# A change to a kernel

A Trainium2 kernel in raw Bass. Each change is traced through the code before it is run; then its result is given, and at the end why.

## The inputs

From the reference program:

~~~python
kernel_name = 'mk_conv_seq_d2_conv_nchw384_r4_236d52'
~~~

The reference program's inputs, by name, type and shape:

~~~text
x: float32 [32, 96, 16, 16]
L0_conv_qkv_w: float32 [96, 288]
L0_conv_qkv_b: float32 [288]
L0_conv_proj_w: float32 [96, 96]
L0_conv_proj_b: float32 [96]
L0_conv_rel_bias: float32 [225, 12]
L0_conv_norm1_g: float32 [96]
L0_conv_norm1_b: float32 [96]
L0_conv_norm2_g: float32 [96]
L0_conv_norm2_b: float32 [96]
L0_conv_fc1_w: float32 [96, 384]
L0_conv_fc1_b: float32 [384]
L0_conv_fc2_w: float32 [384, 96]
L0_conv_fc2_b: float32 [96]
L1_conv_ln_g: float32 [96, 16, 16]
L1_conv_ln_b: float32 [96, 16, 16]
L1_conv_wq_p: float32 [8, 12, 12]
L1_conv_bq_p: float32 [8, 12]
L1_conv_wq_d: float32 [96, 1, 3, 3]
L1_conv_bq_d: float32 [96]
L1_conv_wk_p: float32 [8, 12, 12]
L1_conv_bk_p: float32 [8, 12]
L1_conv_wk_d: float32 [96, 1, 3, 3]
L1_conv_bk_d: float32 [96]
L1_conv_wv_p: float32 [8, 12, 12]
L1_conv_bv_p: float32 [8, 12]
L1_conv_wv_d: float32 [96, 1, 3, 3]
L1_conv_bv_d: float32 [96]
L1_conv_alpha: float32 [8]
L1_conv_w_f: float32 [96, 96]
L1_conv_b_f: float32 [96]
~~~

## The kernel

This version passes the check below. Parts that the changes do not touch are left out, as marked.

~~~python
from contextlib import ExitStack
import numpy as np
import concourse.bass as bass
from concourse import mybir
ALU = mybir.AluOpType
ACT = mybir.ActivationFunctionType
AX_X = mybir.AxisListType.X
F32 = mybir.dt.float32
B, C, H, W = 32, 96, 16, 16
N = H * W
HEADS, HD = 12, 8
WS, SS = 8, 4
WN = WS * WS
GROUP = 4
NG = HEADS // GROUP
PAIRS = 2
HP = HEADS // 2
SC = HEADS * WN
VC = HD + 1
HID = 4 * C
HT = HID // 128
REL = 2 * WS - 1
NH2, HC = 8, 12
SET_HEADS = 3
SET = SET_HEADS * HC
SETS = -(-NH2 // SET_HEADS)
EPS = 1e-5
SCALE = HD ** -0.5
PADW = W + 2
SIDE = 3
TAPS = SIDE * SIDE
STACK = SIDE * SET + SIDE + 1
ROWS = H * PADW
CHUNK = 2 * N
BLOCKED = -1e30
def need(engine, semaphore, count):
    if isinstance(count, int) and count <= 0:
        return
    engine.wait_ge(semaphore, count)
def image_loop(engine, step, tail=1):
    step(0, 0, 0)
    step(1, 0, 1)
    with engine.Fori(1, B // 2 - tail) as i:
        step(i * 2, i, 0)
        step(i * 2 + 1, i, 1)
    for half in range(B // 2 - tail, B // 2):
        step(half * 2, half, 0)
        step(half * 2 + 1, half, 1)
def past(t):
    return isinstance(t, int) and t >= B
def is_image(t, other):
    return isinstance(t, int) and t == other
def build(nc, a, debug=None):
    ctx = ExitStack()
    with ctx:
        def sb(name, shape, dt=F32):
            return ctx.enter_context(nc.sbuf_tensor(name, shape, dt))
        def sem(name):
            return ctx.enter_context(nc.semaphore(name))
        stream = sb("stream", [C, B * N])
        ident = sb("ident", [128, 128])
        center = sb("center", [C, C])
        average = sb("average", [C, C])
        w = {name: sb(name, shape) for name, shape in (
            ("fc1", [C, HID]), ("fc2", [128, HT, C]), ("fc1_b", [128, HT]), ("fc2_b", [C, 1]),
            ("norm2_g", [C, 1]), ("norm2_b", [C, 1]),
            ("ln_g", [C, N]), ("ln_b", [C, N]),
            ("point", [3 * SET, SETS, SET]), ("point_b", [3 * SET, SETS]),
            ("taps", [3 * SET, SETS, TAPS]), ("taps_b", [3 * SET, SETS]),
            ("final", [C, C]), ("final_b", [C, 1]), ("alpha", [C, 1]),
            ("block_mask", [C, C]))}
        weights_in = sem("weights_in")
        zeroed_points = sem("zeroed_points")
        with ExitStack() as p1:
            window_attention(nc, p1, a, sem, stream, ident, center, average, w, weights_in, zeroed_points)
        if debug == 1:
            dump(nc, sem, stream, a["out"])
            return
        mixed = sb("mixed", [C, B * N])
        stats = sb("stats", [C, B, 6])
        with ExitStack() as p2:
            mlp(nc, p2, sem, stream, mixed, stats, center, average, w)
        if debug == 2:
            dump(nc, sem, mixed, a["out"])
            return
        with ExitStack() as p3:
            channel_attention(nc, p3, sem, mixed, stats, ident, average, w, a["c_stack_ones"], a["out"])
# ... lines 88 to 91 left out
        def _(sp):
            for t in range(B):
                sp.dma_start(out[t].rearrange("c h w -> c (h w)"), stream[:, t * N:(t + 1) * N]).then_inc(done, 16)
            sp.wait_ge(done, 16 * B)
def grid(ap, width=W):
    return ap.rearrange("p (r c) -> p r c", c=width)
def windows(ap):
    return ap.rearrange("p (a w r c) -> p a w r c", a=2, w=2, r=WS)
def weight_loads(a, w):
    def column(name, k=0, n=C):
        return a[name][k * n:(k + 1) * n].rearrange("(c a) -> c a", a=1)
# ... lines 103 to 115 left out
    for k, n in enumerate("qkv"):
# ... lines 117 to 121 left out
        for name, flat in (("point_b", a[f"L1_conv_b{n}_p"].rearrange("h (c a) -> (h c) a", a=1)),
                           ("taps", a[f"L1_conv_w{n}_d"].rearrange("c a i j -> c (a i j)")),
                           ("taps_b", a[f"L1_conv_b{n}_d"].rearrange("(c a) -> c a", a=1))):
            for g in range(SETS):
                count = min(SET, C - g * SET)
                loads.append((w[name][k * SET:k * SET + count, g] if name == "taps" else
                              w[name][k * SET:k * SET + count, g:g + 1], flat[g * SET:g * SET + count]))
    loads += [(w["alpha"][h * HC:(h + 1) * HC, :],
               a["L1_conv_alpha"][h:h + 1].rearrange("(b a) -> b a", a=1).to_broadcast((HC, 1))) for h in range(NH2)]
    return loads
def window_attention(nc, ctx, a, sem, stream, ident, center, average, w_late, weights_in, zeroed_points):
    def sb(name, shape, dt=F32):
        return ctx.enter_context(nc.sbuf_tensor(name, shape, dt))
    def bank(name, count=1):
        return ctx.enter_context(nc.psum_tensor(name, [128, count, 512], F32))
    head_mask = sb("head_mask", [C, GROUP])
    shift_mask = sb("shift_mask", [128, PAIRS, WN])
    rel_rows = sb("rel_rows", [128, WN, HEADS])
    bias = sb("bias", [128, PAIRS, SC])
    w_in = sb("w_in", [C, 3 * C])
    w_qkv = sb("w_qkv", [C, 3 * C])
    w_proj = sb("w_proj", [C, C])
    cols = sb("cols", [C, 7])
    b_q = sb("b_q", [C, 1])
    b_k = sb("b_k", [C, 1])
    b_v = sb("b_v", [C, 1])
    b_kj = sb("b_kj", [C, GROUP])
    b_proj = sb("b_proj", [C, 1])
    x_in = sb("x_in", [C, 2, N])
    squares = sb("squares", [C, N])
    log_var = sb("log_var", [C, N])
    eps = sb("eps", [C, 1])
    rstd = sb("rstd", [C, N])
    normed = sb("normed", [C, 2 * PAIRS, 2, WN])
    q_sb = sb("q_sb", [C, N])
    k_blocks = sb("k_blocks", [C, GROUP, N])
    v_blocks = sb("v_blocks", [128, 2, PAIRS, HP + 2, 2, 2, VC])
    scores = sb("scores", [128, PAIRS, SC])
    peak = sb("peak", [128, PAIRS, HEADS])
    probs_t = sb("probs_t", [128, SC])
    recip = sb("recip", [128, HEADS])
    heads_out = sb("heads_out", [128, C])
    out_t = sb("out_t", [C, N])
    ps_scores = bank("ps_scores", NG)
    ps_probs = bank("ps_probs", 2)
    ps_out = bank("ps_out")
    ps_a = bank("ps_a")
    ps_b = bank("ps_b")
    centred = ps_a[0:C, 0, 0:N]
    ps_q = ps_a[0:C, 0, 0:N]
    ps_k = ps_a[0:C, 0, N:2 * N]
    ps_var = ps_b[0:C, 0, 0:N]
    ps_v = ps_b[:, 0, 0:2 * PAIRS * C].rearrange("p (w c) -> p w c", c=C)
    ps_proj = ps_b[0:C, 0, 0:N]
    ps_pv = ps_out[:, 0, 0:HP * 4 * VC].rearrange("p (q w e c) -> p q w e c", q=HP, w=2, e=2)
    ps_ot = ps_out[0:C, 0, 384:512]
    consts_in = sem("consts_in")
    rel_in = sem("rel_in")
    rel_dup = sem("rel_dup")
    set_up = sem("set_up")
    pe_set = sem("pe_set")
    zeroed = sem("zeroed")
    x_landed = [sem("x_landed0"), sem("x_landed1")]
    s = {n: sem(n) for n in (
        "rolled", "centred_ready", "squares_ready", "var_ready", "log_ready", "rstd_ready", "normed_ready",
        "qk_ready", "q_copied", "k_copied_act", "k_copied_dve", "v_ready", "v_copied",
        "scores_ready", "biased", "peak_ready", "shifted", "probs_ready", "turned", "turned_copied",
        "pv_ready", "recip_ready", "heads_ready", "ot_ready", "ot_copied", "proj_ready", "residual_done")}
    x = a["x"]
    block = ctx.enter_context(nc.Block())
    @block.sync
    def _(sp):
        for dst, src in (
            (ident[:, :], a["c_ident"]), (center[:, :], a["c_center"]), (average[:, :], a["c_average"]),
            (head_mask[:, :], a["c_head_mask"]), (shift_mask[:, :, :], a["c_shift_mask"]),
            (w_in[:, :], a["L0_conv_qkv_w"]), (w_proj[:, :], a["L0_conv_proj_w"]),
            (cols[:, 0:1], a["L0_conv_norm1_g"].rearrange("(c a) -> c a", a=1)),
            (cols[:, 1:2], a["L0_conv_norm1_b"].rearrange("(c a) -> c a", a=1)),
            *((cols[:, 2 + k:3 + k], a["L0_conv_qkv_b"][k * C:(k + 1) * C].rearrange("(c a) -> c a", a=1))
              for k in range(3)),
            (cols[:, 5:6], a["L0_conv_proj_b"].rearrange("(c a) -> c a", a=1)),
        ):
            sp.dma_start(dst, src).then_inc(consts_in, 16)
        late = weight_loads(a, w_late)
        def step(t, half, par):
            need(sp, s["rolled"], (t - 1) * 3)
            xt = x[bass.ds(t, 1)] if not isinstance(t, int) else x[t:t + 1]
            xt = xt.rearrange("a c h w -> c (a h w)")
            sp.dma_start(x_in[:, par, 0:N - SS * W], xt[:, SS * W:N]).then_inc(x_landed[par], 16)
            sp.dma_start(x_in[:, par, N - SS * W:N], xt[:, 0:SS * W]).then_inc(x_landed[par], 16)
        image_loop(sp, step)
        sp.wait_ge(zeroed_points, 4)
        for dst, src in late:
            sp.dma_start(dst, src).then_inc(weights_in, 16)
        sp.wait_ge(weights_in, 16 * len(late))
    @block.gpsimd
    def _(pool):
        nc.gpsimd.memset(w_late["point"][:, :, :], 0.0).then_inc(zeroed_points, 1)
        nc.gpsimd.memset(w_late["taps"][:, :, :], 0.0).then_inc(zeroed_points, 1)
        nc.gpsimd.memset(w_late["point_b"][:, :], 0.0).then_inc(zeroed_points, 1)
        nc.gpsimd.memset(w_late["taps_b"][:, :], 0.0).then_inc(zeroed_points, 1)
        nc.gpsimd.memset(v_blocks[:, :, :, :, :, :, :], 0.0).then_inc(zeroed, 1)
        nc.gpsimd.memset(eps[:, :], EPS).then_inc(zeroed, 1)
        pool.wait_ge(zeroed, 2)
        for e in range(2):
            for par in range(2):
                nc.gpsimd.memset(v_blocks[64 * e:64 * e + 64, par, :, :, :, e, HD:VC], 1.0).then_inc(zeroed, 1)
        def subtract_peak(t, p):
            u = t * 2 + p
            pool.wait_ge(s["peak_ready"], u + 1)
            sc = scores[:, p, :].rearrange("p (h m) -> p h m", m=WN)
            nc.gpsimd.tensor_tensor(sc, sc, peak[:, p, :].unsqueeze(2).to_broadcast((128, HEADS, WN)),
                                    ALU.subtract).then_inc(s["shifted"], 1)
        subtract_peak(0, 0)
        def step(t, half, par):
            subtract_peak(t, 1)
            if not is_image(t, B - 1):
                subtract_peak(t + 1, 0)
        image_loop(pool, step)
    @block.scalar
    def _(act):
        table = a["L0_conv_rel_bias"].rearrange("(r c) h -> r (c h)", c=REL)
        for y in range(WS):
            for x_at in range(WS):
                act.dma_start(rel_rows[y * WS + x_at:y * WS + x_at + 1, :, :].rearrange("p (r c) h -> p r (c h)", r=WS),
                              table[y:y + WS, x_at * HEADS:(x_at + WS) * HEADS].unsqueeze(0)).then_inc(rel_in, 16)
        act.wait_ge(rel_in, 16 * WN)
        act.dma_start(rel_rows[WN:128, :, :], rel_rows[0:WN, :, :]).then_inc(rel_dup, 16)
        def square(t):
            act.wait_ge(s["centred_ready"], t + 1)
            need(act, s["var_ready"], t)
            nc.scalar.activation(squares[:, :], centred, ACT.Square).then_inc(s["squares_ready"], 1)
        def inverse_deviation(t):
            act.wait_ge(s["var_ready"], t + 1)
            need(act, s["rstd_ready"], t)
            nc.scalar.activation(log_var[:, :], ps_var, ACT.Ln, bias=eps[:, 0:1]).then_inc(s["log_ready"], 1)
            act.wait_ge(s["log_ready"], t + 1)
            need(act, s["normed_ready"], t)
            nc.scalar.activation(rstd[:, :], log_var[:, :], ACT.Exp, scale=-0.5).then_inc(s["rstd_ready"], 1)
        def copy_q_k(t):
            act.wait_ge(s["qk_ready"], t + 1)
            need(act, s["scores_ready"], t * 2)
            nc.scalar.activation(q_sb[:, :], ps_q, ACT.Identity, bias=b_q[:, 0:1], scale=SCALE).then_inc(s["q_copied"], 1)
            for j in range(2):
                nc.scalar.activation(k_blocks[:, j, :], ps_k, ACT.Identity, bias=b_kj[:, j:j + 1],
                                     scale=head_mask[:, j:j + 1]).then_inc(s["k_copied_act"], 1)
        def exponent(t, p):
            act.wait_ge(s["shifted"], t * 2 + p + 1)
            nc.scalar.activation(scores[:, p, :], scores[:, p, :], ACT.Exp).then_inc(s["probs_ready"], 1)
        def copy_turned(t, p):
            u = t * 2 + p
            act.wait_ge(s["turned"], u + 1)
            need(act, s["pv_ready"], u)
            nc.scalar.copy(probs_t[:, :].rearrange("p (k c) -> p k c", k=2), ps_probs[:, :, 0:SC // 2]).then_inc(s["turned_copied"], 1)
        def copy_ot(t, p):
            act.wait_ge(s["ot_ready"], t * 2 + p + 1)
            need(act, s["proj_ready"], t)
            nc.scalar.copy(out_t[:, p * 2 * WN:(p + 1) * 2 * WN], ps_ot).then_inc(s["ot_copied"], 1)
        nc.scalar.preload_act_table_set("natural_log_exp_and_others")
        act.wait_ge(zeroed, 6)
        act.wait_ge(set_up, 7)
        square(0)
        inverse_deviation(0)
        copy_q_k(0)
        exponent(0, 0)
        def step(t, half, par):
            last = is_image(t, B - 1)
            if not last:
                square(t + 1)
            if not is_image(t, 0):
                copy_ot(t - 1, 1)
            copy_turned(t, 0)
            if not last:
                inverse_deviation(t + 1)
            exponent(t, 1)
            if not last:
                copy_q_k(t + 1)
            copy_ot(t, 0)
            copy_turned(t, 1)
            if not last:
                exponent(t + 1, 0)
        image_loop(act, step)
        copy_ot(B - 1, 1)
    @block.vector
    def _(dve):
        def fold(k):
            dve.wait_ge(set_up, k)
        dve.wait_ge(consts_in, 16 * 13)
        nc.vector.tensor_scalar(w_qkv[:, :], w_in[:, :], cols[:, 0:1], None, ALU.mult).then_inc(set_up, 1)
        dve.wait_ge(pe_set, 3)
        nc.vector.tensor_tensor(b_q[:, :], ps_a[0:C, 0, 0:1], cols[:, 2:3], ALU.add).then_inc(set_up, 1)
        nc.vector.tensor_tensor(b_k[:, :], ps_a[0:C, 0, 1:2], cols[:, 3:4], ALU.add).then_inc(set_up, 1)
        nc.vector.tensor_tensor(b_v[:, :], ps_a[0:C, 0, 2:3], cols[:, 4:5], ALU.add).then_inc(set_up, 1)
        fold(3)
        nc.vector.tensor_scalar(b_q[:, :], b_q[:, :], SCALE, None, ALU.mult).then_inc(set_up, 1)
# ... lines 317 to 320 left out
        for p in range(PAIRS):
            nc.vector.tensor_tensor(bias[:, p, :].rearrange("p (h m) -> p h m", m=WN),
                                    rel_rows[:, ::-1, :].rearrange("p m h -> p h m"),
                                    shift_mask[:, p, :].unsqueeze(1).to_broadcast((128, HEADS, WN)),
                                    ALU.add).then_inc(set_up, 1)
        dve.wait_ge(zeroed, 6)
        def roll(t, half, par):
            dve.wait_ge(x_landed[par], (half + 1) * 32)
            src = grid(x_in[:, par, :])
            dst = windows(stream[:, bass.ds(t * N, N)])
            for w, c0, n, at in ((0, 0, WS, SS), (1, 0, SS, WS + SS), (1, SS, SS, 0)):
                nc.vector.tensor_copy(dst[:, :, w, :, c0:c0 + n],
                                      src[:, :, at:at + n].rearrange("p (a r) c -> p a r c", a=2)).then_inc(s["rolled"], 1)
        def normalise(t):
            dve.wait_ge(s["rstd_ready"], t + 1)
            need(dve, s["v_ready"], t)
            def twice(ap):
                return ap.rearrange("p (w m) -> p w m", m=WN).unsqueeze(2).to_broadcast((C, 2 * PAIRS, 2, WN))
            nc.vector.tensor_tensor(normed[:, :, :, :], twice(centred), twice(rstd[:, :]),
                                    ALU.mult).then_inc(s["normed_ready"], 1)
        def copy_k(t):
            dve.wait_ge(s["qk_ready"], t + 1)
            dve.wait_ge(s["k_copied_act"], (t + 1) * 2)
            need(dve, s["scores_ready"], t * 2)
            for j in range(2, GROUP):
                nc.vector.tensor_scalar(k_blocks[:, j, :], ps_k, b_k[:, 0:1], head_mask[:, j:j + 1],
                                        ALU.add, ALU.mult).then_inc(s["k_copied_dve"], 1)
        def copy_v(t, par):
            dve.wait_ge(s["v_ready"], t + 1)
            need(dve, s["pv_ready"], (t - 1) * 2)
            for e in range(2):
                src = ps_v[64 * e:64 * e + 64].rearrange("p w (q e d) -> p w q e d", q=HP, e=2)
                for p in range(PAIRS):
                    nc.vector.tensor_copy(v_blocks[64 * e:64 * e + 64, par, p, 0:HP, :, e, 0:HD],
                                          src[:, 2 * p:2 * p + 2, :, e, :].rearrange("p w q d -> p q w d")).then_inc(s["v_copied"], 1)
        def add_bias(t, p):
            u = t * 2 + p
            dve.wait_ge(s["scores_ready"], u + 1)
            need(dve, s["turned"], u - 1)
            nc.vector.tensor_tensor(scores[:, p, :].rearrange("p (g c) -> p g c", g=NG),
                                    ps_scores[:, :, 0:GROUP * WN],
                                    bias[:, p, :].rearrange("p (g c) -> p g c", g=NG), ALU.add).then_inc(s["biased"], 1)
            dve.wait_ge(s["biased"], u + 1)
            need(dve, s["shifted"], u - 1)
            nc.vector.tensor_reduce(peak[:, p, :], scores[:, p, :].rearrange("p (h m) -> p h m", m=WN),
                                    AX_X, ALU.max).then_inc(s["peak_ready"], 1)
        def weigh_heads(t, p):
            u = t * 2 + p
            dve.wait_ge(s["pv_ready"], u + 1)
            need(dve, s["heads_ready"], u * 2)
            for w in range(2):
                rows = slice(64 * w, 64 * w + 64)
                nc.vector.reciprocal(recip[rows, :].rearrange("p (q e) -> p q e", e=2),
                                     ps_pv[rows, :, w, :, HD]).then_inc(s["recip_ready"], 1)
            dve.wait_ge(s["recip_ready"], (u + 1) * 2)
            need(dve, s["ot_ready"], u)
            for w in range(2):
                rows = slice(64 * w, 64 * w + 64)
                r = recip[rows, :].rearrange("p (q e) -> p q e", e=2).unsqueeze(3).to_broadcast((64, HP, 2, HD))
                nc.vector.tensor_tensor(heads_out[rows, :].rearrange("p (q e d) -> p q e d", q=HP, e=2),
                                        ps_pv[rows, :, w, :, 0:HD], r, ALU.mult).then_inc(s["heads_ready"], 1)
        def add_residual(t):
            dve.wait_ge(s["proj_ready"], t + 1)
            dst = stream[:, bass.ds(t * N, N)]
            nc.vector.scalar_tensor_tensor(out=dst, in0=ps_proj, scalar=b_proj[:, 0:1], in1=dst,
                                           op0=ALU.add, op1=ALU.add).then_inc(s["residual_done"], 1)
        roll(0, 0, 0)
        roll(1, 0, 1)
        normalise(0)
        copy_k(0)
        copy_v(0, 0)
        add_bias(0, 0)
        def step(t, half, par):
            last = is_image(t, B - 1)
            if not last and not is_image(t, B - 2):
                roll(t + 2, half + 1, par)
            add_bias(t, 1)
            if not last:
                normalise(t + 1)
            weigh_heads(t, 0)
            if not is_image(t, 0):
                add_residual(t - 1)
            if not last:
                copy_k(t + 1)
                copy_v(t + 1, 1 - par)
                add_bias(t + 1, 0)
            weigh_heads(t, 1)
        image_loop(dve, step)
        add_residual(B - 1)
    @block.tensor
    def _(pe):
        pe.wait_ge(consts_in, 16 * 13)
        for k in range(3):
            nc.tensor.matmul(ps_a[0:C, 0, k:k + 1], w_in[:, k * C:(k + 1) * C], cols[:, 1:2],
                             start=True, stop=True, skip_group_check=True).then_inc(pe_set, 1)
        pe.wait_ge(set_up, 4)
        nc.tensor.matmul(ps_b[0:C, 0, 0:1], w_proj[:, :], b_v[:, 0:1], start=True, stop=True).then_inc(pe_set, 1)
        pe.wait_ge(set_up, 7)
        def centre(t):
            pe.wait_ge(s["rolled"], (t + 1) * 3)
            need(pe, s["q_copied"], t)
            need(pe, s["k_copied_dve"], t * 2)
            nc.tensor.matmul(centred, center[:, :], stream[:, bass.ds(t * N, N)],
                             start=True, stop=True).then_inc(s["centred_ready"], 1)
        def spread(t):
            pe.wait_ge(s["squares_ready"], t + 1)
            need(pe, s["v_copied"], t * 4)
            nc.tensor.matmul(ps_var, average[:, :], squares[:, :], start=True, stop=True).then_inc(s["var_ready"], 1)
        def make_q_k(t):
            pe.wait_ge(s["normed_ready"], t + 1)
            nc.tensor.matmul(ps_q, w_qkv[:, 0:C], normed[:, :, 0, :], start=True, stop=True)
            nc.tensor.matmul(ps_k, w_qkv[:, C:2 * C], normed[:, :, 0, :], start=True, stop=True,
                             skip_group_check=True).then_inc(s["qk_ready"], 1)
        def make_v(t):
            pe.wait_ge(s["normed_ready"], t + 1)
            pe.wait_ge(s["log_ready"], t + 1)
            need(pe, s["residual_done"], t - 1)
            for w in range(2 * PAIRS):
                twice = normed[:, w, :, :].rearrange("p e m -> p (e m)")
                mm = nc.tensor.matmul(ps_v[:, w, :], twice, w_qkv[:, 2 * C:3 * C], start=True, stop=True,
                                      skip_group_check=True)
            mm.then_inc(s["v_ready"], 1)
        def score(t, p):
            u = t * 2 + p
            pe.wait_ge(s["q_copied"], t + 1)
            pe.wait_ge(s["k_copied_act"], (t + 1) * 2)
            pe.wait_ge(s["k_copied_dve"], (t + 1) * 2)
            need(pe, s["biased"], u)
            for g in range(NG):
                ch = slice(32 * g, 32 * g + 32)
                for w in range(2):
                    tokens = slice((2 * p + w) * WN, (2 * p + w + 1) * WN)
                    q, k = q_sb[ch, tokens], k_blocks[ch, :, tokens]
                    mm = nc.tensor.matmul(ps_scores[64 * w:64 * w + 64, g, 0:GROUP * WN], q, k, start=True, stop=True)
            mm.then_inc(s["scores_ready"], 1)
        def turn(t, p):
            u = t * 2 + p
            pe.wait_ge(s["probs_ready"], u + 1)
            need(pe, s["turned_copied"], u)
            for q in range(HP):
                mm = nc.tensor.transpose(ps_probs[:, q // 3, (q % 3) * 128:(q % 3 + 1) * 128],
                                         scores[:, p, q * 128:(q + 1) * 128], ident[:, :])
            mm.then_inc(s["turned"], 1)
        def weigh(t, p, par):
            u = t * 2 + p
            pe.wait_ge(s["turned_copied"], u + 1)
            pe.wait_ge(s["v_copied"], (t + 1) * 4)
            need(pe, s["ot_copied"], u)
            for q in range(HP):
                mm = nc.tensor.matmul(ps_out[:, 0, q * 4 * VC:(q + 3) * 4 * VC], probs_t[:, q * 128:(q + 1) * 128],
                                      v_blocks[:, par, p, q:q + 3, :, :, :].rearrange("p q w e c -> p (q w e c)"),
                                      start=True, stop=True, skip_group_check=True)
            mm.then_inc(s["pv_ready"], 1)
        def turn_heads(t, p):
            u = t * 2 + p
            pe.wait_ge(s["heads_ready"], (u + 1) * 2)
            nc.tensor.transpose(ps_ot, heads_out[:, :], ident[:, :]).then_inc(s["ot_ready"], 1)
        def project(t, spreads):
            pe.wait_ge(s["ot_copied"], (t + 1) * 2)
            pe.wait_ge(s["log_ready"], spreads)
            nc.tensor.matmul(ps_proj, w_proj[:, :], out_t[:, :], start=True, stop=True).then_inc(s["proj_ready"], 1)
        centre(0)
        spread(0)
        make_q_k(0)
        make_v(0)
        score(0, 0)
        def step(t, half, par):
            last = is_image(t, B - 1)
            score(t, 1)
            if not last:
                centre(t + 1)
            if not is_image(t, 0):
                turn_heads(t - 1, 1)
            turn(t, 0)
            if not last:
                spread(t + 1)
            weigh(t, 0, par)
            if not is_image(t, 0):
                project(t - 1, B if last else t + 2)
            if not last:
                make_q_k(t + 1)
            turn_heads(t, 0)
            turn(t, 1)
            if not last:
                make_v(t + 1)
                score(t + 1, 0)
            weigh(t, 1, par)
        image_loop(pe, step)
        turn_heads(B - 1, 1)
        project(B - 1, B)
def chunk_loop(engine, step):
    n = B * N // CHUNK
    step(0, 0, 0)
    step(1, 0, 1)
    with engine.Fori(1, n // 2 - 1) as i:
        step(i * 2, i, 0)
        step(i * 2 + 1, i, 1)
    step(n - 2, n // 2 - 1, 0)
    step(n - 1, n // 2 - 1, 1)
def mlp(nc, ctx, sem, stream, mixed, stats, center, average, w):
    CHUNKS = B * N // CHUNK
    def sb(name, shape, dt=F32):
        return ctx.enter_context(nc.sbuf_tensor(name, shape, dt))
    with ExitStack() as norm:
        ps_centred = norm.enter_context(nc.psum_tensor("ps_centred", [128, 2, CHUNK], F32))
        ps_var = norm.enter_context(nc.psum_tensor("ps_var2", [128, 2, CHUNK], F32))
        squares, log_var, rstd = (norm.enter_context(nc.sbuf_tensor(n, [C, 2, CHUNK], F32))
                                  for n in ("squares2", "log_var2", "rstd2"))
        eps = norm.enter_context(nc.sbuf_tensor("eps2", [C, 1], F32))
        eps_set = sem("eps_set")
        s = {n: sem(n + "_2") for n in ("centred_ready", "squares_ready", "var_ready", "log_ready",
                                        "rstd_ready", "normed_ready")}
        with nc.Block() as block:
            @block.gpsimd
            def _(pool):
                nc.gpsimd.memset(eps[:, :], EPS).then_inc(eps_set, 1)
            @block.tensor
            def _(pe):
                def centre(k, par):
                    need(pe, s["normed_ready"], k - 1)
                    nc.tensor.matmul(ps_centred[0:C, par, :], center[:, :], stream[:, bass.ds(k * CHUNK, CHUNK)],
                                     start=True, stop=True).then_inc(s["centred_ready"], 1)
                def spread(k, par):
                    pe.wait_ge(s["squares_ready"], k + 1)
                    need(pe, s["log_ready"], k - 1)
                    nc.tensor.matmul(ps_var[0:C, par, :], average[:, :], squares[:, par, :],
                                     start=True, stop=True).then_inc(s["var_ready"], 1)
                def step(k, half, par):
                    if not is_image(k, CHUNKS - 1):
                        centre(k + 1, 1 - par)
                    spread(k, par)
                centre(0, 0)
                chunk_loop(pe, step)
            @block.scalar
            def _(act):
                act.wait_ge(eps_set, 1)
                def square(k, par):
                    act.wait_ge(s["centred_ready"], k + 1)
                    need(act, s["var_ready"], k - 1)
                    nc.scalar.activation(squares[:, par, :], ps_centred[0:C, par, :],
                                         ACT.Square).then_inc(s["squares_ready"], 1)
                def step(k, half, par):
                    if not is_image(k, CHUNKS - 1):
                        square(k + 1, 1 - par)
                    act.wait_ge(s["var_ready"], k + 1)
                    need(act, s["rstd_ready"], k - 1)
                    nc.scalar.activation(log_var[:, par, :], ps_var[0:C, par, :], ACT.Ln,
                                         bias=eps[:, 0:1]).then_inc(s["log_ready"], 1)
                    act.wait_ge(s["log_ready"], k + 1)
                    need(act, s["normed_ready"], k - 1)
                    nc.scalar.activation(rstd[:, par, :], log_var[:, par, :], ACT.Exp,
                                         scale=-0.5).then_inc(s["rstd_ready"], 1)
                nc.scalar.preload_act_table_set("natural_log_exp_and_others")
                square(0, 0)
                chunk_loop(act, step)
            @block.vector
            def _(dve):
                def step(k, half, par):
                    dve.wait_ge(s["rstd_ready"], k + 1)
                    nc.vector.tensor_tensor(mixed[:, bass.ds(k * CHUNK, CHUNK)], ps_centred[0:C, par, :],
                                            rstd[:, par, :], ALU.mult).then_inc(s["normed_ready"], 1)
                chunk_loop(dve, step)
    fc1 = sb("fc1_scaled", [C, HID])
# ... lines 584 to 586 left out
    ps_hidden = ctx.enter_context(nc.psum_tensor("ps_hidden", [128, 2 * HT, CHUNK], F32))
    ps_y = ctx.enter_context(nc.psum_tensor("ps_y", [128, 2, CHUNK], F32))
# ... lines 589 to 591 left out
    QUARTERS = 4
    block = ctx.enter_context(nc.Block())
    @block.tensor
    def _(pe):
        for k in range(HT):
            nc.tensor.matmul(ps_y[:, 0, k:k + 1], w["fc1"][:, k * 128:(k + 1) * 128], w["norm2_b"][:, :],
                             start=True, stop=True, skip_group_check=True).then_inc(pe_set, 1)
        pe.wait_ge(set_up, 2)
        def up(k, par):
            need(pe, s["gelu_ready"], (k - 1) * HT)
            for h in range(HT):
                nc.tensor.matmul(ps_hidden[:, par * HT + h, :], fc1[:, h * 128:(h + 1) * 128],
                                 mixed[:, bass.ds(k * CHUNK, CHUNK)], start=True, stop=True).then_inc(s["hidden_ready"], 1)
        def down(k, par):
            need(pe, s["sum_ready"], k - 1)
            for h in range(HT):
                pe.wait_ge(s["gelu_ready"], k * HT + h + 1)
                mm = nc.tensor.matmul(ps_y[0:C, par, :], w["fc2"][:, h, :], hidden[:, par, h, :],
                                      start=(h == 0), stop=(h == HT - 1))
            mm.then_inc(s["y_ready"], 1)
        def step(k, half, par):
            if not is_image(k, CHUNKS - 1):
                up(k + 1, 1 - par)
            down(k, par)
        up(0, 0)
        chunk_loop(pe, step)
    @block.scalar
    def _(act):
        act.wait_ge(set_up, 2)
        def step(k, half, par):
            need(act, s["y_ready"], k - 1)
            for h in range(HT):
                act.wait_ge(s["hidden_ready"], k * HT + h + 1)
                nc.scalar.activation(hidden[:, par, h, :], ps_hidden[:, par * HT + h, :], ACT.Gelu,
                                     bias=fc1_b[:, h:h + 1]).then_inc(s["gelu_ready"], 1)
        chunk_loop(act, step)
    @block.vector
    def _(dve):
        nc.vector.tensor_scalar(fc1[:, :], w["fc1"][:, :], w["norm2_g"][:, 0:1], None, ALU.mult).then_inc(set_up, 1)
        dve.wait_ge(pe_set, HT)
        nc.vector.tensor_tensor(fc1_b[:, :], ps_y[:, 0, 0:HT], w["fc1_b"][:, :], ALU.add).then_inc(set_up, 1)
        def step(k, half, par):
            dve.wait_ge(s["y_ready"], k + 1)
            need(dve, s["mixed_ready"], (k - 1) * 2 * QUARTERS)
            nc.vector.scalar_tensor_tensor(out=summed[:, par, :], in0=ps_y[0:C, par, :], scalar=w["fc2_b"][:, 0:1],
                                           in1=stream[:, bass.ds(k * CHUNK, CHUNK)],
                                           op0=ALU.add, op1=ALU.add).then_inc(s["sum_ready"], 1)
            dve.wait_ge(s["sum_ready"], k + 1)
            for j in range(2):
                src = windows(summed[:, par, j * N:(j + 1) * N])
                dst = mixed[:, bass.ds(k * CHUNK + j * N, N)].rearrange("p (a r b c) -> p a r b c", a=4, r=SS, b=4)
                blocks, order = (slice(1, 4, 2), slice(0, 3, 2)), (slice(None), slice(None, None, -1))
                for top in range(2):
                    for left in range(2):
                        rows, cs = slice(top * SS, top * SS + SS), slice(left * SS, left * SS + SS)
                        nc.vector.tensor_copy(
                            dst[:, blocks[top], :, blocks[left], :].rearrange("p a r b c -> p a b r c"),
                            src[:, order[top], order[left], rows, cs]).then_inc(s["mixed_ready"], 1)
            for j in range(2):
                dve.wait_ge(s["mixed_ready"], k * 2 * QUARTERS + (j + 1) * QUARTERS)
                nc.vector.bn_stats(stats[:, bass.ds(k * 2 + j, 1), :], mixed[:, bass.ds(k * CHUNK + j * N, N)]).then_inc(s["stats_ready"], 1)
        chunk_loop(dve, step)
def channel_attention(nc, ctx, sem, mixed, stats, ident, average, w, stack_ones, out):
    def sb(name, shape, dt=F32):
        return ctx.enter_context(nc.sbuf_tensor(name, shape, dt))
    def bank(name, count=1):
        return ctx.enter_context(nc.psum_tensor(name, [128, count, 512], F32))
# ... lines 659 to 684 left out
    padded_x = nc.dram_tensor("padded_x", (B, SETS * SET, PADW * PADW), F32, kind="Internal").ap()
# ... lines 686 to 711 left out
    SHIFT_LOADS, MOVES = SIDE, SETS
    def pads_zeroed(engine):
        engine.wait_ge(zeroed, 3)
    block = ctx.enter_context(nc.Block())
    @block.sync
    def _(sp):
        sp.dma_start(x_stack[SIDE * SET:STACK, :, :, :], stack_ones).then_inc(ones_in, 16)
        pads_zeroed(sp)
        def write(t, par):
            pads_zeroed(sp)
            sp.wait_ge(s["x_padded"], t + 1)
            sp.dma_start(padded_x[bass.ds(t, 1)].rearrange("a p m -> (a p) m"), x_pad[:, par, :, :].rearrange("p r c -> p (r c)")).then_inc(written[par], 16)
        def stack(t, half, par):
            pads_zeroed(sp)
            sp.wait_ge(written[par], (half + 1) * 16)
            need(sp, s["conv_ready"], (t - 1) * SETS)
            for i in range(SIDE):
                sp.dma_start(x_stack[i * SET:(i + 1) * SET, par, :, :],
                             padded_x[bass.ds(t, 1), :, i * PADW:i * PADW + ROWS].rearrange("a (s c) m -> (a c) s m", c=SET)
                             ).then_inc(stacked[par], 16)
        def store(t, par):
            pads_zeroed(sp)
            sp.wait_ge(s["y_ready"], t + 1)
            sp.dma_start(out[bass.ds(t, 1)].rearrange("a c h w -> c (a h w)"), y_sb[:, par, :]).then_inc(out_done[par], 16)
        write(0, 0)
        stack(0, 0, 0)
        write(1, 1)
        stack(1, 0, 1)
        write(2, 0)
        def step(t, half, par):
            if not past(t + 2):
                stack(t + 2, half + 1, par)
            if not past(t + 3):
                write(t + 3, 1 - par)
            if not is_image(t, 0):
                store(t - 1, 1 - par)
        image_loop(sp, step, tail=2)
        store(B - 1, 1)
        for par in range(2):
            sp.wait_ge(out_done[par], 16 * (B // 2))
    @block.gpsimd
    def _(pool):
        nc.gpsimd.memset(products[:, :, :, :], 0.0).then_inc(zeroed, 1)
        nc.gpsimd.memset(eps[:, :], EPS).then_inc(zeroed, 1)
        nc.gpsimd.memset(x_pad[:, :, :, :], 0.0).then_inc(zeroed, 1)
    @block.scalar
    def _(act):
# ... lines 759 to 765 left out
        def scale(t):
            pads_zeroed(act)
            need(act, s["scaled"], t)
            nc.scalar.copy(moment[:, :], moments[:, bass.ds(t, 1), :].rearrange("p a b -> p (a b)")).then_inc(s["moment_ready"], 1)
            pads_zeroed(act)
            act.wait_ge(s["moment_ready"], t + 1)
# ... lines 772 to 774 left out
        def pad_x(t, par):
            pads_zeroed(act)
            act.wait_ge(s["normed"], t + 1)
            nc.scalar.copy(x_pad[0:C, par, 1:H + 1, 1:W + 1], grid(mixed[:, bass.ds(t * N, N)])).then_inc(s["x_padded"], 1)
        def evacuate(t, half, par, g):
            act.wait_ge(s["conv_ready"], t * SETS + g + 1)
            need(act, s["tok_ready"], t - 1)
            need(act, v_moved[par], half * 16 * MOVES)
            nc.scalar.copy(qkv[:, par, g, :], ps_qkv[0:3 * SET, g, 0:N]).then_inc(s["evacuated"], 1)
        def move_v(t, par):
            act.wait_ge(s["evacuated"], (t + 1) * SETS)
            need(act, s["av_ready"], t - 1)
            for g in range(SETS):
                count = min(SET, C - g * SET)
                act.dma_start(v_sb[g * SET:g * SET + count, par, :],
                              qkv[2 * SET:2 * SET + count, par, g, :]).then_inc(v_moved[par], 16)
        def exponent(t):
            act.wait_ge(s["neg_ready"], t + 1)
            need(act, s["recip_ready"], t)
            nc.scalar.activation(logits[:, :], logits[:, :], ACT.Exp, bias=neg_peak[:, 0:1],
                                 accum_out=row_sum[:, 0:1]).then_inc(s["exp_ready"], 1)
        def copy_av(t):
            act.wait_ge(s["av_ready"], t + 1)
            need(act, s["final_ready"], t)
            nc.scalar.copy(av_sb[:, :], ps_av).then_inc(s["av_copied"], 1)
        scale(0)
        pad_x(0, 0)
        scale(1)
        pad_x(1, 1)
        for g in range(SETS):
            act.wait_ge(weights_turned, SIDE * (g + 1))
            nc.scalar.copy(conv_w[:, g, :, :], ps_qkv[0:STACK, g, 0:SIDE * 3 * SET].rearrange("p (j m) -> p j m", j=SIDE)).then_inc(weights_copied, 1)
        act.wait_ge(weights_turned, SIDE * SETS + 1)
        nc.scalar.copy(final_w[:, :], ps_gram).then_inc(weights_copied, 1)
        scale(2)
        pad_x(2, 0)
# ... lines 811 to 813 left out
        def step(t, half, par):
            if not is_image(t, 0):
                copy_av(t - 1)
            move_v(t, par)
            if not past(t + 3):
                pad_x(t + 3, 1 - par)
            if not past(t + 1):
                evacuate(t + 1, half + par, 1 - par, 0)
            if not past(t + 4):
                scale(t + 4)
            exponent(t)
            if not past(t + 1):
                evacuate(t + 1, half + par, 1 - par, 1)
                evacuate(t + 1, half + par, 1 - par, 2)
        image_loop(act, step, tail=2)
        copy_av(B - 1)
    @block.vector
    def _(dve):
# ... lines 832 to 866 left out
        def make_logits(t):
# ... lines 868 to 876 left out
            nc.vector.tensor_scalar(neg_peak[:, :], peak[:, :], -1.0, None, ALU.mult).then_inc(s["neg_ready"], 1)
        def normalise(t):
            dve.wait_ge(s["exp_ready"], t + 1)
            nc.vector.reciprocal(recip_sum[:, :], row_sum[:, :]).then_inc(s["recip_ready"], 1)
            dve.wait_ge(s["recip_ready"], t + 1)
            need(dve, s["av_ready"], t)
            nc.vector.tensor_scalar(attn[:, :], logits[:, :], recip_sum[:, 0:1], None, ALU.mult).then_inc(s["attn_ready"], 1)
# ... lines 884 to 903 left out
        def step(t, half, par):
            if not past(t + 3):
                affine(t + 3, half + 1 + par, 1 - par)
            copy_tokens(t)
            if not is_image(t, 0):
                finish(t - 1, half if par else half - 1, 1 - par)
            make_logits(t)
            normalise(t)
        image_loop(dve, step, tail=2)
        finish(B - 1, B // 2 - 1, 1)
    @block.tensor
    def _(pe):
        nc.tensor.matmul(ps_moments, average[:, :], stats[:, :, 1::3], start=True, stop=True).then_inc(moments_pe, 1)
        pe.wait_ge(moments_set, 6)
        nc.tensor.matmul(ps_moments, average[:, :], spread2[:, :, :], start=True, stop=True).then_inc(moments_pe, 1)
        for g in range(SETS):
            pe.wait_ge(products_set, 3 * (g + 1))
            for j in range(SIDE):
                nc.tensor.transpose(ps_qkv[0:STACK, g, j * 3 * SET:(j + 1) * 3 * SET], products[:, g, j, :],
                                    ident[0:3 * SET, 0:3 * SET]).then_inc(weights_turned, 1)
        nc.tensor.transpose(ps_gram, w["final"][:, :], ident[0:C, 0:C]).then_inc(weights_turned, 1)
        pe.wait_ge(weights_copied, SETS + 1)
        pe.wait_ge(ones_in, 16)
        def convolve(t, half, par, g):
            pe.wait_ge(stacked[par], (half + 1) * 16 * SHIFT_LOADS)
            need(pe, s["evacuated"], (t - 1) * SETS + g + 1)
            for j in range(SIDE):
                mm = nc.tensor.matmul(ps_qkv[0:3 * SET, g, 0:N], conv_w[:, g, j, :],
                                      grid(x_stack[:, par, g, :], PADW)[:, :, j:j + W],
                                      start=(j == 0), stop=(j == SIDE - 1))
            mm.then_inc(s["conv_ready"], 1)
        def turn_tokens(t, par):
            need(pe, s["tok_copied"], t * 2)
            for g in range(SETS):
                pe.wait_ge(s["evacuated"], t * SETS + g + 1)
                for n in range(2):
                    mm = nc.tensor.transpose(ps_tok[:, n, g, :], qkv[0:2 * SET, par, g, n * 128:(n + 1) * 128],
                                             ident[0:2 * SET, 0:2 * SET])
            mm.then_inc(s["tok_ready"], 1)
        def gram(t):
            pe.wait_ge(s["tok_copied"], (t + 1) * 2)
            need(pe, s["logits_ready"], t)
            for n in range(2):
                mm = nc.tensor.matmul(ps_gram, tokens[:, n, 1, 0:C], tokens[:, n, 0, 0:C], start=(n == 0), stop=(n == 1))
            mm.then_inc(s["gram_ready"], 1)
        def attend(t, half, par):
            pe.wait_ge(s["attn_ready"], t + 1)
            pe.wait_ge(v_moved[par], (half + 1) * 16 * MOVES)
            need(pe, s["av_copied"], t)
            nc.tensor.matmul(ps_av, attn[:, :], v_sb[:, par, :], start=True, stop=True).then_inc(s["av_ready"], 1)
        def finalise(t):
            pe.wait_ge(s["av_copied"], t + 1)
            need(pe, s["y_ready"], t)
            nc.tensor.matmul(ps_y, final_w[:, :], av_sb[:, :], start=True, stop=True).then_inc(s["final_ready"], 1)
        for g in range(SETS):
            convolve(0, 0, 0, g)
        def step(t, half, par):
            turn_tokens(t, par)
            if not past(t + 1):
                convolve(t + 1, half + par, 1 - par, 0)
            if not is_image(t, 0):
                finalise(t - 1)
            gram(t)
            if not past(t + 1):
                convolve(t + 1, half + par, 1 - par, 1)
                convolve(t + 1, half + par, 1 - par, 2)
            attend(t, half, par)
        image_loop(pe, step, tail=2)
        finalise(B - 1)
_INS = ['x', 'L0_conv_qkv_w', 'L0_conv_qkv_b', 'L0_conv_proj_w', 'L0_conv_proj_b', 'L0_conv_rel_bias',
# ... lines 974 to 1002 left out
def kernel(**inputs):
# ... lines 1004 to 1008 left out
    for name, v in {**given, **constants()}.items():
        arrays[f"in_{name}"] = v
        args[name] = nc.dram_tensor(f"in_{name}", v.shape, mybir.dt.from_np(v.dtype), kind="ExternalInput").ap()
    args["out"] = nc.dram_tensor("out_0", (B, C, H, W), F32, kind="ExternalOutput").ap()
# ... lines 1013 to 1016 left out
~~~

## The check

Each version is built for the chip and then run in the instruction-level simulator with its race detector on. The run must end, and the outputs must be finite and agree with the reference within bounds. A version can fail by a data race, a semaphore race, a deadlock, NaN or inf, wrong values, a read of memory that it has not written, or a refusal by the build. The simulator fills memory that was never written with NaN and refuses most reads of bytes that still belong to an earlier tile. The race detector takes semaphore waits and drains, with what follows from them, as order. Queue order serves between TensorE's matmuls and transposes, except in the row-tile case below; on another engine it does not order a compute instruction's write after an earlier compute instruction's read, whatever the distance. It also counts as data races, when nothing orders them, two engines on one PSUM bank and 32-partition quadrant, reads included; two matmuls from different row tiles of one tiling mode into one bank and quadrant; and two Pool instructions in which different Q7 cores both read or both write the same 16 partitions, the cores being counted from each operand's start partition. A wait on an engine's compute instruction covers its earlier compute instructions. Most reads of SBUF or PSUM bytes last written under another tensor's name are refused, padding included.

## Change 1, to the kernel above

~~~diff
--- before.py
+++ after.py
@@ -37,6 +37,10 @@
     if isinstance(count, int) and count <= 0:
         return
     engine.wait_ge(semaphore, count)
+def led_image_loop(engine, step):
+    step(-2, -1, 0)
+    step(-1, -1, 1)
+    image_loop(engine, step)
 def image_loop(engine, step, tail=1):
     step(0, 0, 0)
     step(1, 0, 1)
@@ -46,6 +50,8 @@
     for half in range(B // 2 - tail, B // 2):
         step(half * 2, half, 0)
         step(half * 2 + 1, half, 1)
+def real(t):
+    return not isinstance(t, int) or 0 <= t < B
 def past(t):
     return isinstance(t, int) and t >= B
 def is_image(t, other):
@@ -161,15 +167,17 @@
     probs_t = sb("probs_t", [128, SC])
     recip = sb("recip", [128, HEADS])
     heads_out = sb("heads_out", [128, C])
-    out_t = sb("out_t", [C, N])
-    ps_scores = bank("ps_scores", NG)
+    out_t = sb("out_t", [C, 2, N])
+    ps_scores = bank("ps_scores", 2)
     ps_probs = bank("ps_probs", 2)
     ps_out = bank("ps_out")
+    ps_centred = bank("ps_centred")
     ps_a = bank("ps_a")
     ps_b = bank("ps_b")
-    centred = ps_a[0:C, 0, 0:N]
+    centred = ps_centred[0:C, 0, 0:N]
     ps_q = ps_a[0:C, 0, 0:N]
     ps_k = ps_a[0:C, 0, N:2 * N]
+    all_scores = ps_scores[:, :, :].rearrange("p b c -> p (b c)")[:, 0:SC]
     ps_var = ps_b[0:C, 0, 0:N]
     ps_v = ps_b[:, 0, 0:2 * PAIRS * C].rearrange("p (w c) -> p w c", c=C)
     ps_proj = ps_b[0:C, 0, 0:N]
@@ -232,11 +240,9 @@
             sc = scores[:, p, :].rearrange("p (h m) -> p h m", m=WN)
             nc.gpsimd.tensor_tensor(sc, sc, peak[:, p, :].unsqueeze(2).to_broadcast((128, HEADS, WN)),
                                     ALU.subtract).then_inc(s["shifted"], 1)
-        subtract_peak(0, 0)
         def step(t, half, par):
+            subtract_peak(t, 0)
             subtract_peak(t, 1)
-            if not is_image(t, B - 1):
-                subtract_peak(t + 1, 0)
         image_loop(pool, step)
     @block.scalar
     def _(act):
@@ -273,35 +279,32 @@
             act.wait_ge(s["turned"], u + 1)
             need(act, s["pv_ready"], u)
             nc.scalar.copy(probs_t[:, :].rearrange("p (k c) -> p k c", k=2), ps_probs[:, :, 0:SC // 2]).then_inc(s["turned_copied"], 1)
-        def copy_ot(t, p):
+        def copy_ot(t, p, par):
             act.wait_ge(s["ot_ready"], t * 2 + p + 1)
-            need(act, s["proj_ready"], t)
-            nc.scalar.copy(out_t[:, p * 2 * WN:(p + 1) * 2 * WN], ps_ot).then_inc(s["ot_copied"], 1)
+            need(act, s["proj_ready"], t - 1)
+            nc.scalar.copy(out_t[:, par, p * 2 * WN:(p + 1) * 2 * WN], ps_ot).then_inc(s["ot_copied"], 1)
         nc.scalar.preload_act_table_set("natural_log_exp_and_others")
         act.wait_ge(zeroed, 6)
         act.wait_ge(set_up, 7)
-        square(0)
-        inverse_deviation(0)
-        copy_q_k(0)
-        exponent(0, 0)
         def step(t, half, par):
-            last = is_image(t, B - 1)
-            if not last:
-                square(t + 1)
-            if not is_image(t, 0):
-                copy_ot(t - 1, 1)
-            copy_turned(t, 0)
-            if not last:
-                inverse_deviation(t + 1)
-            exponent(t, 1)
-            if not last:
-                copy_q_k(t + 1)
-            copy_ot(t, 0)
-            copy_turned(t, 1)
-            if not last:
+            if real(t):
+                copy_ot(t, 0, par)
+                copy_turned(t, 1)
+            if real(t + 2):
+                square(t + 2)
+            if real(t + 1):
                 exponent(t + 1, 0)
-        image_loop(act, step)
-        copy_ot(B - 1, 1)
+            if real(t + 2):
+                inverse_deviation(t + 2)
+            if real(t):
+                copy_ot(t, 1, par)
+            if real(t + 1):
+                copy_turned(t + 1, 0)
+            if real(t + 2):
+                copy_q_k(t + 2)
+            if real(t + 1):
+                exponent(t + 1, 1)
+        led_image_loop(act, step)
     @block.vector
     def _(dve):
         def fold(k):
@@ -358,7 +361,7 @@
             dve.wait_ge(s["scores_ready"], u + 1)
             need(dve, s["turned"], u - 1)
             nc.vector.tensor_tensor(scores[:, p, :].rearrange("p (g c) -> p g c", g=NG),
-                                    ps_scores[:, :, 0:GROUP * WN],
+                                    all_scores.rearrange("p (g c) -> p g c", g=NG),
                                     bias[:, p, :].rearrange("p (g c) -> p g c", g=NG), ALU.add).then_inc(s["biased"], 1)
             dve.wait_ge(s["biased"], u + 1)
             need(dve, s["shifted"], u - 1)
@@ -384,28 +387,26 @@
             dst = stream[:, bass.ds(t * N, N)]
             nc.vector.scalar_tensor_tensor(out=dst, in0=ps_proj, scalar=b_proj[:, 0:1], in1=dst,
                                            op0=ALU.add, op1=ALU.add).then_inc(s["residual_done"], 1)
-        roll(0, 0, 0)
-        roll(1, 0, 1)
-        normalise(0)
-        copy_k(0)
-        copy_v(0, 0)
-        add_bias(0, 0)
         def step(t, half, par):
-            last = is_image(t, B - 1)
-            if not last and not is_image(t, B - 2):
+            if real(t + 2):
                 roll(t + 2, half + 1, par)
-            add_bias(t, 1)
-            if not last:
-                normalise(t + 1)
-            weigh_heads(t, 0)
-            if not is_image(t, 0):
+            if real(t + 1):
+                add_bias(t + 1, 0)
+            if real(t - 1):
                 add_residual(t - 1)
-            if not last:
-                copy_k(t + 1)
-                copy_v(t + 1, 1 - par)
-                add_bias(t + 1, 0)
-            weigh_heads(t, 1)
-        image_loop(dve, step)
+            if real(t):
+                weigh_heads(t, 1)
+            if real(t + 2):
+                normalise(t + 2)
+            if real(t + 1):
+                add_bias(t + 1, 1)
+            if real(t + 2):
+                copy_k(t + 2)
+            if real(t + 1):
+                weigh_heads(t + 1, 0)
+            if real(t + 2):
+                copy_v(t + 2, par)
+        led_image_loop(dve, step)
         add_residual(B - 1)
     @block.tensor
     def _(pe):
@@ -418,23 +419,23 @@
         pe.wait_ge(set_up, 7)
         def centre(t):
             pe.wait_ge(s["rolled"], (t + 1) * 3)
-            need(pe, s["q_copied"], t)
-            need(pe, s["k_copied_dve"], t * 2)
+            need(pe, s["normed_ready"], t)
             nc.tensor.matmul(centred, center[:, :], stream[:, bass.ds(t * N, N)],
                              start=True, stop=True).then_inc(s["centred_ready"], 1)
         def spread(t):
             pe.wait_ge(s["squares_ready"], t + 1)
-            need(pe, s["v_copied"], t * 4)
+            need(pe, s["residual_done"], t - 2)
             nc.tensor.matmul(ps_var, average[:, :], squares[:, :], start=True, stop=True).then_inc(s["var_ready"], 1)
         def make_q_k(t):
             pe.wait_ge(s["normed_ready"], t + 1)
+            need(pe, s["q_copied"], t)
+            need(pe, s["k_copied_dve"], t * 2)
             nc.tensor.matmul(ps_q, w_qkv[:, 0:C], normed[:, :, 0, :], start=True, stop=True)
             nc.tensor.matmul(ps_k, w_qkv[:, C:2 * C], normed[:, :, 0, :], start=True, stop=True,
                              skip_group_check=True).then_inc(s["qk_ready"], 1)
         def make_v(t):
             pe.wait_ge(s["normed_ready"], t + 1)
             pe.wait_ge(s["log_ready"], t + 1)
-            need(pe, s["residual_done"], t - 1)
             for w in range(2 * PAIRS):
                 twice = normed[:, w, :, :].rearrange("p e m -> p (e m)")
                 mm = nc.tensor.matmul(ps_v[:, w, :], twice, w_qkv[:, 2 * C:3 * C], start=True, stop=True,
@@ -451,7 +452,7 @@
                 for w in range(2):
                     tokens = slice((2 * p + w) * WN, (2 * p + w + 1) * WN)
                     q, k = q_sb[ch, tokens], k_blocks[ch, :, tokens]
-                    mm = nc.tensor.matmul(ps_scores[64 * w:64 * w + 64, g, 0:GROUP * WN], q, k, start=True, stop=True)
+                    mm = nc.tensor.matmul(all_scores[64 * w:64 * w + 64, g * GROUP * WN:(g + 1) * GROUP * WN], q, k, start=True, stop=True)
             mm.then_inc(s["scores_ready"], 1)
         def turn(t, p):
             u = t * 2 + p
@@ -475,39 +476,37 @@
             u = t * 2 + p
             pe.wait_ge(s["heads_ready"], (u + 1) * 2)
             nc.tensor.transpose(ps_ot, heads_out[:, :], ident[:, :]).then_inc(s["ot_ready"], 1)
-        def project(t, spreads):
+        def project(t, par, vs):
             pe.wait_ge(s["ot_copied"], (t + 1) * 2)
-            pe.wait_ge(s["log_ready"], spreads)
-            nc.tensor.matmul(ps_proj, w_proj[:, :], out_t[:, :], start=True, stop=True).then_inc(s["proj_ready"], 1)
-        centre(0)
-        spread(0)
-        make_q_k(0)
-        make_v(0)
-        score(0, 0)
+            pe.wait_ge(s["v_copied"], vs * 4)
+            nc.tensor.matmul(ps_proj, w_proj[:, :], out_t[:, par, :], start=True, stop=True).then_inc(s["proj_ready"], 1)
         def step(t, half, par):
-            last = is_image(t, B - 1)
-            score(t, 1)
-            if not last:
-                centre(t + 1)
-            if not is_image(t, 0):
-                turn_heads(t - 1, 1)
-            turn(t, 0)
-            if not last:
-                spread(t + 1)
-            weigh(t, 0, par)
-            if not is_image(t, 0):
-                project(t - 1, B if last else t + 2)
-            if not last:
-                make_q_k(t + 1)
-            turn_heads(t, 0)
-            turn(t, 1)
-            if not last:
-                make_v(t + 1)
-                score(t + 1, 0)
-            weigh(t, 1, par)
-        image_loop(pe, step)
-        turn_heads(B - 1, 1)
-        project(B - 1, B)
+            if real(t):
+                turn_heads(t, 0)
+                turn(t, 1)
+            if real(t - 1):
+                project(t - 1, 1 - par, B if is_image(t, B - 1) else t + 2)
+            if real(t + 2):
+                centre(t + 2)
+            if real(t):
+                weigh(t, 1, par)
+            if real(t + 2):
+                spread(t + 2)
+            if real(t + 1):
+                score(t + 1, 1)
+            if real(t):
+                turn_heads(t, 1)
+            if real(t + 1):
+                turn(t + 1, 0)
+            if real(t + 2):
+                make_q_k(t + 2)
+            if real(t + 1):
+                weigh(t + 1, 0, 1 - par)
+            if real(t + 2):
+                make_v(t + 2)
+                score(t + 2, 0)
+        led_image_loop(pe, step)
+        project(B - 1, 1, B)
 def chunk_loop(engine, step):
     n = B * N // CHUNK
     step(0, 0, 0)
~~~

### Trace

1. The diff, hunk by hunk.
- `led_image_loop` runs `step(-2, -1, 0)` and `step(-1, -1, 1)`, then `image_loop`; `real(t)` is new.
- `out_t` becomes `[C, 2, N]`. `ps_scores` goes from 3 banks to 2. `ps_centred` is a new bank that takes `centred` out of `ps_a`. `all_scores` is a flat view of 768 columns.
- Pool: `step` does peaks (t,0) and (t,1).
- Scalar: `copy_ot` gains `par` and waits on `proj_ready` at `t - 1`; its step is reordered, two images ahead.
- Vector: `add_bias` reads `all_scores`; its step is reordered.
- Tensor: `centre` waits on `normed_ready`; `spread` waits on `residual_done` at `t - 2` and drops `v_copied`; `make_q_k` gains the `q_copied` and `k_copied_dve` waits; `make_v` drops `residual_done`; `score` writes `all_scores`; `project` takes `par` and `vs`, and waits on `v_copied`; its step is reordered.

2. PSUM space: scores 2, probs 2, out 1, centred 1, a 1, b 1 is 8 banks. Before, it was 3+2+1+1+1 = 8. The total fits exactly. `out_t` grows by 256 fp32, which is 1 KiB per partition.

3. Lead trips on Vector, Scalar and Tensor. With t = -2, Vector runs `roll(0, 0, 0)`, `normalise(0)`, `copy_k(0)`, `copy_v(0, 0)`; Scalar runs `square(0)`, `inverse_deviation(0)`, `copy_q_k(0)`; Tensor runs `centre(0)`, `spread(0)`, `make_q_k(0)`, `make_v(0)`, `score(0, 0)`. `roll(0, 0, 0)` waits for `x_landed[0]` at 32, which is the first image's two loads. Each other wait has its producer in this same list, so nothing blocks before `score(0, 0)`.

4. `score(0, 0)`: do its matmuls share a bank? The destination is `all_scores[64 * w:64 * w + 64, g * GROUP * WN:(g + 1) * GROUP * WN]`, with `GROUP * WN` = 256. For g = 0 the columns are 0:256, for g = 1 they are 256:512, for g = 2 they are 512:768. A bank holds 512 fp32, so g = 0 and g = 1 are in bank 0 of `ps_scores` and g = 2 is in bank 1. No output crosses a bank, so each matmul is legal alone.

5. Which row tiles are these? The operands are `q_sb[ch, tokens]` and `k_blocks[ch, :, tokens]` with `ch = slice(32 * g, 32 * g + 32)`. The contraction is over 32 partitions starting at 0, 32 and 64, so g picks row tile 0, 1 or 2. The output is 64 partitions at 0 or 64, the same sizes for every g, hence one tiling mode. In order the issues are (g0,w0), (g0,w1), (g1,w0), (g1,w1). For w = 0, g0 and g1 both write bank 0, partitions 0 to 63, so quadrants 0 and 1, from row tiles 0 and 1. For w = 1 the same holds in quadrants 2 and 3.

6. Does anything order the g0 and g1 matmuls? The only waits are ahead of the loop: `q_copied`, `k_copied_act`, `k_copied_dve`, and `need(pe, s["biased"], u)`. The sole increment is `mm.then_inc(s["scores_ready"], 1)` after the last matmul. No wait falls between g = 0 and g = 1. Could queue order serve? The check excepts row tiles from it, and the Trainium skill's PSUM page says that different row tiles cannot access one bank at the same time and that software must synchronise them. Disjoint columns do not help: that page reports `PSUM_COLLISION` for two row tiles in one bank and quadrant. The old layout, `ps_scores[..., g, 0:GROUP * WN]`, gave each g its own bank, so the change removes that separation. This is a data race in the first `score`, and in all 64 calls.

7. Remaining place: `spread` dropped its `v_copied` wait while `ps_var` overlays `ps_v` in `ps_b`. For t = -1, `spread(1)` follows `centre(1)`, which waits for `rolled` at 6. The third copy of `roll(1, 0, 1)` is behind `copy_v(0, 0)` on Vector, and a wait on that copy covers Vector's earlier compute instructions. At t = 0, `rolled` at 9 covers `copy_v(1, 1)` likewise. The middle trip t = 10 has `rolled` at 39 from `roll(12)`, behind `copy_v(11)`. This suspicion closes with `pe.wait_ge(s["rolled"], (t + 1) * 3)`.

8. `make_v` dropped `residual_done`. `project(t - 1)` precedes `spread(t + 2)`, whose `need(pe, s["residual_done"], t - 2)` asks, for image t + 2, for t residuals, i.e. images 0 to t - 1. `make_v(t + 2)` comes later and waits for `log_ready` too. The bank has no open reader then.

9. `project` itself: at t = 1, `project(0, 0, 3)` waits for `v_copied` at 12, so `ps_v` of images 0 to 2 is read. In the final `project(B - 1, 1, B)` the count is 128, which 32 images give. `out_t[:, par]` reuse is held by `proj_ready` at `t - 1`: image 2 needs one projection, image 0's.

10. Deadlock in a middle step t? Vector's `add_bias(t + 1, 0)` needs `score(t + 1, 0)`, which ends Tensor's step t - 1. `add_residual(t - 1)` needs `project(t - 1)`, which needs `ot_copied` at 2t from Scalar's step t - 1. Just ahead of it, `turn(t, 1)` needs `probs_ready` from `exponent(t, 1)` in Scalar's step t - 1. `weigh(t + 1, 0)` needs `ot_copied` at 2t + 2, given by `copy_ot(t, 1)`, which stands before `copy_turned(t + 1, 0)` on Scalar. No cycle appears. In the last steps `real(t + 2)` and `real(t + 1)` drop images 32 and 33 everywhere alike.

11. Weighing: steps 3 and 10 leave the run able to reach `score(0, 0)`, and steps 7 to 9 close the other bank reuse. The fault in steps 4 to 6 does not depend on the schedule and is met in the first `score`. The forecast is a data race: row tiles 0 and 1 writing one bank and quadrant without any semaphore between.

Verdict before the run: it fails with a data race (chance of passing: 4 in 100).

### Result

The version was refused by the build.

~~~text
ValueError: Tensor name 'ps_centred' already used (TensorDebugInfo(tensor_name='ps_centred', format='NHC', shape=VecI64([128, 1, 512])))
  line 1012, in kernel: build(nc, args)
  line 88, in build: mlp(nc, p2, sem, stream, mixed, stats, center, average, w)
  line 524, in mlp: ps_centred = norm.enter_context(nc.psum_tensor("ps_centred", [128, 2, CHUNK], F32))
~~~

## Trying a fix

The message says that the tensor name `ps_centred` is already used. Its `[128, 1, 512]` is the first holder's shape, from the change's new `bank("ps_centred")` in `window_attention`. `p1` closes before `mlp` runs, yet the name stays taken, so line 524, `nc.psum_tensor("ps_centred", [128, 2, CHUNK], F32)`, is refused. The first bank needs a name of its own; renaming there touches only the change's line. No other printed tensor name is added.

The build stopped before the race of step 6 could show: `g` = 0 and `g` = 1 write columns 0:256 and 256:512 of one bank from row tiles 0 and 1. Three row tiles cannot have separate banks among two, and the eight banks are spent. A completion semaphore between those groups keeps the layout, so both faults are mended here.

~~~diff
--- before.py
+++ after.py
@@ -172,5 +172,5 @@
     ps_probs = bank("ps_probs", 2)
     ps_out = bank("ps_out")
-    ps_centred = bank("ps_centred")
+    ps_centred = bank("ps_centred_1")
     ps_a = bank("ps_a")
     ps_b = bank("ps_b")
@@ -194,5 +194,5 @@
         "rolled", "centred_ready", "squares_ready", "var_ready", "log_ready", "rstd_ready", "normed_ready",
         "qk_ready", "q_copied", "k_copied_act", "k_copied_dve", "v_ready", "v_copied",
-        "scores_ready", "biased", "peak_ready", "shifted", "probs_ready", "turned", "turned_copied",
+        "first_scored", "scores_ready", "biased", "peak_ready", "shifted", "probs_ready", "turned", "turned_copied",
         "pv_ready", "recip_ready", "heads_ready", "ot_ready", "ot_copied", "proj_ready", "residual_done")}
     x = a["x"]
@@ -454,4 +454,7 @@
                     q, k = q_sb[ch, tokens], k_blocks[ch, :, tokens]
                     mm = nc.tensor.matmul(all_scores[64 * w:64 * w + 64, g * GROUP * WN:(g + 1) * GROUP * WN], q, k, start=True, stop=True)
+                if g == 0:
+                    mm.then_inc(s["first_scored"], 1)
+                    pe.wait_ge(s["first_scored"], u + 1)
             mm.then_inc(s["scores_ready"], 1)
         def turn(t, p):
~~~

The new name frees line 524. Each `score` call increments `first_scored` once, after both `g` = 0 matmuls, and waits for `u + 1` before `g` = 1; `g` = 2 has the other bank. The count depends on no other engine, so it adds no deadlock. PSUM stays at eight banks and one semaphore is added. The remaining risk is a hidden fault in the reordered two-image schedule, whose printed waits appear to cover each reuse, or a clash with a left-out name. Chance of passing: 86 in 100.

The patched version passed the check.

The pass confirms that the rename and the semaphore together remove the refusal and leave no fault that the check finds; the patched version was not run on a chip. No run had the rename alone, so the race of step 6 was never reported. The patch cures the name clash, keeps the two-bank layout, and gives up overlap between the `g` = 0 and `g` = 1 matmuls. Renaming the tensor in `mlp` would serve equally.

## Why change 1 failed

The build's rule, which the message shows here, is that a name passed to `nc.psum_tensor` or `nc.sbuf_tensor` as this kernel passes it serves once per kernel, even after its context has closed. Before the change only `mlp` used this one, and `centred` was a view of `ps_a`.

The second rule comes from the check's text: two matmuls from different row tiles of one tiling mode may not share a bank and quadrant unordered. One bank per g in `ps_scores` protected the old lines.

On a chip. The build refuses this version, so no program exists and nothing reaches a chip.

The trace in hindsight. The counts of step 2 hold, but it looked only at the new bank's space and never checked its name. The name stands in a printed line of `mlp`, and the suffixed names beside it, such as `"ps_var2"` and `"eps2"`, hinted that names must differ across phases. The trace assumed that a bank that fits is accepted.

Steps 4 to 6 describe a second fault by the check's rules, but the build's refusal came first and no run reported it. The patched version orders the two groups with `first_scored`. Its pass agrees with steps 7 to 10, which found the other reuses and the schedule sound. Step 11 went wrong in saying that the run could reach `score(0, 0)`, and the verdict in forecasting a data race: the build refused the version, so no run began.

To carry over. When a change adds a named SBUF or PSUM tensor, search the name string through every phase of the kernel, including phases whose contexts open after the first has closed.
